# A change to a kernel

A Trainium2 kernel in raw Bass. Each change is traced through the code before it is run; then its result is given, and at the end why.

## The inputs

From the reference program:

~~~python
kernel_name = 'mk_xattn_ffn_d2_seqx_r8_806e46'
~~~

The reference program's inputs, by name, type and shape:

~~~text
x: float32 [4, 256, 256]
itok_BxS_13_99985: int32 [4, 256]
ctx_2048: float32 [4, 256, 256]
mask_BxS2_bk0: bool [4, 256]
L0_ffn_gate_w: float32 [32, 256]
L0_ffn_w11: float32 [32, 128, 256]
L0_ffn_w33: float32 [32, 128, 256]
L0_ffn_w22: float32 [32, 256, 128]
L0_ffn_sw1: float32 [256, 256]
L0_ffn_sw2: float32 [256, 256]
L0_ffn_sw3: float32 [256, 256]
L1_ffn_router_w: float32 [256, 8]
L1_ffn_gate_up_w: float32 [8, 256, 256]
L1_ffn_down_w: float32 [8, 128, 256]
L1_ffn_shared_gate_w: float32 [256, 128]
L1_ffn_shared_up_w: float32 [256, 128]
L1_ffn_shared_down_w: float32 [128, 256]
~~~

## The kernel

This version passes the check below. Parts that the changes do not touch are left out, as marked.

~~~python
from contextlib import ExitStack
import concourse.bass as bass
from concourse import mybir
P = 128
F32 = mybir.dt.float32
F32R = mybir.dt.float32r
I32 = mybir.dt.int32
U32 = mybir.dt.uint32
U8 = mybir.dt.uint8
ALU = mybir.AluOpType
ACT = mybir.ActivationFunctionType
AX_X = mybir.AxisListType.X
EPS = 1e-5
# ... lines 14 to 17 left out
def block_kernel(nc, x_in, tok_in, ctx_in, ctxT_in, mask_in, gate0_in, w0_in, gate1_in, w1_in, out):
    B, S, D = x_in.shape
    T = B * S
    NT = T // P
    HW = T // 2
    TH = NT // 2
    NP = NT // 2
    C = D // P
    NEX, M = ctx_in.shape[:2]
    FC = M // P
    NA = NEX * FC
    U = [w0_in.shape[0], w1_in.shape[0]]
    E = [gate0_in.shape[2], gate1_in.shape[2]]
    SH = [U[0] - E[0], U[1] - E[1]]
    BK = [1, 3]
    GU = 4 * P
    WC = GU + D
# ... lines 35 to 39 left out
    with ExitStack() as stack:
        def sb(name, shape, dt=F32):
            return stack.enter_context(nc.sbuf_tensor(name, shape, dt))
        def sem(name):
            return stack.enter_context(nc.semaphore(name))
        ps = stack.enter_context(nc.psum_tensor("ps", [P, 8, HW], F32))
        def gate_bank(b):
            return ps[:, 2 * b, :]
        def up_bank(b):
            return ps[:, 2 * b + 1, :]
        def y_bank(c, h):
            return ps[:, 4 + 2 * c + h, :]
        def half(h):
            return slice(HW * h, HW * h + HW)
# ... lines 54 to 58 left out
        yT = sb("yT", [P, C, T])
        stats = sb("stats", [P, NT, 6])
        meanvar = sb("meanvar", [P, NT, 2])
        veps = sb("veps", [P, NT])
        rstd = sb("rstd", [P, NT])
        shift = sb("shift", [P, NT])
        neghalf = sb("neghalf", [P, 2])
        warm = sb("warm", [P, 2])
        ident = sb("ident", [P, P])
        ctx_sb = sb("ctx_sb", [P, NEX, FC, D])
# ... lines 69 to 76 left out
        w_hi = sb("w_hi", [P, 2, WC], F32R)
        w_lo = sb("w_lo", [P, 2, WC], F32R)
# ... lines 79 to 116 left out
        escale = sb("escale", [P, NT])
        ex = yT[:, :, :].rearrange("p c n -> p (c n)").rearrange("p (t m) -> p t m", m=M)
        exT = sb("exT", [P, NT, FC, P])
# ... lines 120 to 126 left out
        y_evac = [sem(f"y_evac{k}") for k in range(5)]
        y_turned = [sem(f"y_turned{k}") for k in range(5)]
        x_new = [sem(f"x_new{k}") for k in range(5)]
        st_done = [sem(f"st_done{k}") for k in range(4)]
        mv_done = [sem(f"mv_done{k}") for k in range(4)]
        ve_done = [sem(f"ve_done{k}") for k in range(4)]
        rs_done = [sem(f"rs_done{k}") for k in range(4)]
        sh_done = [sem(f"sh_done{k}") for k in range(4)]
# ... lines 135 to 139 left out
        hT_done = [sem(f"hT_done{k}") for k in range(4)]
        gu_done = [sem(f"gu_done{j}") for j in range(3)]
        sil_done = [sem(f"sil_done{j}") for j in range(3)]
        prod_done = [sem(f"prod_done{j}") for j in range(3)]
        act_done = [sem(f"act_done{j}") for j in range(3)]
        act_hi_done = [sem(f"act_hi_done{j}") for j in range(3)]
        act_lo_done = [sem(f"act_lo_done{j}") for j in range(3)]
        down_done = [sem(f"down_done{j}") for j in range(3)]
        gated_done = sem("gated_done")
        w_loaded = [[sem(f"w_loaded{l}_{s}") for s in range(2)] for l in range(2)]
        c_loaded = [[sem(f"c_loaded{l}_{s}") for s in range(2)] for l in range(2)]
        wgu_hi = [sem(f"wgu_hi{l}") for l in range(2)]
        wgu_lo = [sem(f"wgu_lo{l}") for l in range(2)]
        wdn_hi = [sem(f"wdn_hi{l}") for l in range(2)]
        wdn_lo = [sem(f"wdn_lo{l}") for l in range(2)]
# ... lines 155 to 161 left out
        e_done, eT_done, eT_copied, pv_done = sem("e_done"), sem("eT_done"), sem("eT_copied"), sem("pv_done")
        rec_done, escale_done = sem("rec_done"), sem("escale_done")
# ... lines 164 to 171 stand in the diff
            def load_x(p):
                sp.dma_start(x[:, 2 * p:2 * p + 2, :], x_v[:, 2 * p:2 * p + 2, :]).then_inc(x_loaded[p], 16)
# ... lines 174 to 178 left out
            def load_w_again(l, n, s):
                sp.wait_ge(wgu_lo[l], n - 1)
                sp.wait_ge(wdn_lo[l], n - 1)
                load_w(l, n, s)
            def load_c(l, n, s):
                sp.wait_ge(act_done[l + 1], 2 * n - 2)
# ... lines 185 to 228 left out
            for p in range(NP):
                sp.wait_ge(x_new[4], p + 1)
                sp.dma_start(out_v[:, 2 * p:2 * p + 2, :], x[:, 2 * p:2 * p + 2, :]).then_inc(stored, 16)
            sp.wait_ge(stored, 16 * NP)
        @block.gpsimd
        def _(pool):
            pool.memset(neghalf[:, :], -0.5).then_inc(neghalf_ready, 1)
            pool.memset(ident[:, :], 0.0).then_inc(ident_zero, 1)
            pool.wait_ge(ident_zero, 1)
            pool.affine_select(out=ident[:, :], in_=ident[:, :], compare_op=ALU.not_equal, fill=1.0,
# ... lines 239 to 282 stand in the diff
                a.wait_ge(w_loaded[l][s], 16 * q + 16)
                if reuse:
                    a.wait_ge(gu_done[l + 1], 4 * q + 2 * s - 2)
                a.activation(w_hi[:, s, 0:GU], w_raw[:, s, 0:GU], ACT.Copy).then_inc(wgu_hi[l], 1)
            def round_down(l, q, s, reuse=True):
# ... lines 288 to 298 stand in the diff
                a.activation(hn[:, t, :], x[:, t, :], ACT.Identity, bias=shift[:, t:t + 1],
                             scale=rstd[:, t:t + 1]).then_inc(h_odd[k], 1)
            def turned_hi(k, h):
                a.wait_ge(h_turned[k], h + 1)
                for c in range(C):
                    a.activation(hT_hi[:, c, half(h)], y_bank(c, h), ACT.Copy).then_inc(hi_done[k], 1)
            def turned_whole(k, h):
                a.wait_ge(h_turned[k], h + 1)
                for c in range(C):
                    a.activation(hT[:, c, half(h)], y_bank(c, h), ACT.Copy).then_inc(hT_done[k], 1)
            def turned_both(k, h):
                turned_whole(k, h)
                for c in range(C):
                    a.wait_ge(hT_done[k], 2 * h + c + 1)
                    a.activation(hT_hi[:, c, half(h)], hT[:, c, half(h)], ACT.Copy).then_inc(hi_done[k], 1)
            def silu(j, g, b, src, fresh=False):
                if not fresh:
                    a.wait_ge(act_done[j], g - 1)
                a.activation(sil[:, b, :], src, ACT.Silu).then_inc(sil_done[j], 1)
            def silu_gate(j, g, b, fresh=False):
                a.wait_ge(gu_done[j], g + 1)
                silu(j, g, b, gate_bank(b), fresh)
            def silu_gated(g, b):
                a.wait_ge(gated_done, g - 2 * SH[1] + 1)
                silu(2, g, b, gated[:, b, :])
            def round_act(j, g, b, n, s, h, reuse=True):
                a.wait_ge(act_done[j], g + 1)
# ... lines 326 to 335 stand in the diff
                        silu_gated(2 * n + h, h)
                    else:
# ... lines 338 to 343 stand in the diff
            a.wait_ge(neghalf_ready, 1)
            a.activation(warm[:, :], neghalf[:, :], ACT.Silu)
            norm_odd(0, 0)
            round_ctxT(0)
            norm_odd(0, 1)
            turned_hi(0, 0)
# ... lines 350 to 370 stand in the diff
            turned_both(1, 1)
            silu_gate(1, 0, 0, fresh=True)
            silu_gate(1, 1, 1, fresh=True)
            a.wait_ge(logits_done[0], 1)
            a.activation(scores[:, :, :], y_bank(1, 0)[:, 0:NT * E[0]].rearrange("p (t e) -> p t e", e=E[0]),
                         ACT.Sigmoid).then_inc(scores_done[0], 1)
            round_act(1, 0, 0, 0, 0, 0, False)
            round_act(1, 1, 1, 1, 1, 0, False)
            silu_gate(1, 2, 0)
            silu_gate(1, 3, 1)
            round_gate_up(0, 1, 0)
            round_down(0, 0, 1, False)
            round_act(1, 2, 0, 0, 0, 1, False)
            round_act(1, 3, 1, 1, 1, 1, False)
# ... lines 385 to 410 stand in the diff
                if i in (5, 7, 9):
                    norm_odd(3, (i - 5) // 2)
                if i == 8:
                    turned_both(3, 0)
            norm_odd(3, 3)
            turned_both(3, 1)
            silu_gate(2, 0, 0, fresh=True)
            a.wait_ge(logits_done[1], 1)
            a.activation(scores[:, :, 0:E[1]], y_bank(1, 0)[:, 0:NT * E[1]].rearrange("p (t e) -> p t e", e=E[1]),
                         ACT.Copy).then_inc(scores_done[1], 1)
            round_act(2, 0, 0, 0, 0, 0, False)
            a.wait_ge(route[1], NT)
            a.activation(probs[:, :, :], top_v[:, :, 0:TOP_K1], ACT.Sigmoid).then_inc(probs_done, 1)
            silu_gate(2, 1, 1, fresh=True)
            round_act(2, 1, 1, 0, 0, 1, False)
            round_gate_up(1, 1, 0)
            round_down(1, 0, 1, False)
            silu_gated(2, 0)
# ... lines 429 to 446 stand in the diff
                        v.wait_ge(x_loaded[p], 16)
                    else:
                        v.wait_ge(x_new[k], t + 1 if k == 3 else p + 1)
                    v.bn_stats(stats[:, t, :], x[:, t, :]).then_inc(st_done[k], 1)
                for t in (2 * p, 2 * p + 1):
                    v.wait_ge(st_done[k], t + 1)
                    v.bn_aggr(meanvar[:, t, :], stats[:, t, :]).then_inc(mv_done[k], 1)
            def norm_even(k, p):
                t = 2 * p
                v.wait_ge(rs_done[k], p + 1)
                v.tensor_scalar(hn[:, t, :], x[:, t, :], meanvar[:, t, 0:1], rstd[:, t:t + 1],
                                ALU.subtract, ALU.mult).then_inc(h_even[k], 1)
            def turned_lo(k, h):
                for c in range(C):
                    v.wait_ge(hi_done[k], 2 * h + c + 1)
                    v.tensor_tensor(hT_lo[:, c, half(h)], y_bank(c, h) if k == 0 else hT[:, c, half(h)],
                                    hT_hi[:, c, half(h)].bitcast(F32),
                                    ALU.subtract).then_inc(lo_done[k], 1)
            def rest_gate_up(l, n, s):
                v.wait_ge(wgu_hi[l], n + 1)
                v.tensor_tensor(w_lo[:, s, 0:GU], w_raw[:, s, 0:GU], w_hi[:, s, 0:GU].bitcast(F32),
                                ALU.subtract).then_inc(wgu_lo[l], 1)
            def rest_down(l, n, s):
                v.wait_ge(wdn_hi[l], n + 1)
                v.tensor_tensor(w_lo[:, s, GU:WC], w_raw[:, s, GU:WC], w_hi[:, s, GU:WC].bitcast(F32),
                                ALU.subtract).then_inc(wdn_lo[l], 1)
            def plain(j, g, b, fresh=False):
                v.wait_ge(sil_done[j], g + 1)
                if not fresh:
                    v.wait_ge(act_lo_done[j], g - 1)
                v.tensor_tensor(act[:, b, :], sil[:, b, :], up_bank(b), ALU.mult).then_inc(act_done[j], 1)
            def times_prob(g, b, s, h):
                v.wait_ge(gu_done[2], g + 1)
                v.tensor_tensor(gated[:, b, :], gate_bank(b), coef[:, s, half(h)], ALU.mult).then_inc(gated_done, 1)
            def times_up(j, g, b, up):
                v.wait_ge(sil_done[j], g + 1)
                v.tensor_tensor(prod[:, b, :], sil[:, b, :], up, ALU.mult).then_inc(prod_done[j], 1)
            def times_coef(l, g, b, s, h):
                v.wait_ge(prod_done[l + 1], g - 2 * SH[l] + 1)
# ... lines 486 to 512 stand in the diff
                                ALU.subtract).then_inc(ctx_lo_done, 1)
            moments(0, 0)
            moments(0, 1)
            norm_even(0, 0)
            norm_even(0, 1)
            rest_ctxT(0)
            moments(0, 2)
            moments(0, 3)
# ... lines 521 to 524 left out
            for h in range(2):
                v.tensor_scalar(ge1[:, half(h)], tok[:, half(h)], float(PER_EXPERT), None, ALU.is_ge)\
                 .then_inc(ge_done, 1)
                if h == 1:
                    turned_lo(0, 1)
                v.wait_ge(ge_done, 3 * h + 1)
                v.scalar_tensor_tensor(ge2[:, half(h)], tok[:, half(h)], float(2 * PER_EXPERT), ge1[:, half(h)],
                                       ALU.is_ge, ALU.add).then_inc(ge_done, 1)
                v.wait_ge(ge_done, 3 * h + 2)
# ... lines 534 to 542 stand in the diff
                v.wait_ge(prod_done[0], g + 1)
                if g >= 2:
# ... lines 545 to 571 stand in the diff
            v.tensor_copy(iota_f[:, :], iota_i[:, :]).then_inc(route[0], 1)
            v.wait_ge(scores_done[0], 1)
# ... lines 574 to 590 left out
            v.tensor_reduce(g_in[:, :, :], g_eq[:, :, :, :], AX_X, ALU.add).then_inc(route[0], 1)
# ... lines 592 to 596 left out
            v.tensor_tensor(si_v, sc_v, g_in[:, :, :].unsqueeze(3).to_broadcast(four), ALU.mult).then_inc(route[0], 1)
            v.tensor_scalar(gmax[:, :, :], g_in[:, :, :], -1.0, None, ALU.add).then_inc(route[0], 1)
            v.wait_ge(route[0], 23)
# ... lines 600 to 607 stand in the diff
            for t in range(NT):
                v.wait_ge(route[0], 25 + t)
# ... lines 610 to 612 left out
            v.tensor_reduce(w_sum[:, :], top_v[:, :, 0:TOP_K0], AX_X, ALU.add).then_inc(route[0], 1)
# ... lines 614 to 627 left out
            v.tensor_tensor(tied[:, :, :], tied[:, :, :], behind[:, :, :], ALU.mult).then_inc(route[0], 1)
            v.wait_ge(route[0], 48)
            v.tensor_tensor(at_least[:, :, :], at_least[:, :, :], tied[:, :, :], ALU.subtract).then_inc(route[0], 1)
            v.wait_ge(route[0], 49)
            v.tensor_tensor(ctok[0][:, :, :], at_least[:, :, :], s_in[:, :, :], ALU.mult).then_inc(route[0], 1)
# ... lines 633 to 650 stand in the diff
                    v.wait_ge(s_done, i + 1)
                    v.scalar_tensor_tensor(sc1[:, i, :], ps[:, i % 2, 0:M], -float(D) ** -0.5, mask_f[:, b, :],
                                           ALU.mult, ALU.mult).then_inc(sc1_done, 1)
                    v.wait_ge(sc1_done, i + 1)
# ... lines 655 to 661 stand in the diff
                if i >= 3 and i - 3 < NT:
                    t = i - 3
                    p = t // 2
                    if t % 2 == 0:
                        v.wait_ge(e_done, t + 2)
                        v.reciprocal(erec[:, t:t + 2], esum[:, t:t + 2]).then_inc(rec_done, 1)
                        v.wait_ge(rec_done, p + 1)
                        v.tensor_scalar(escale[:, t:t + 2], erec[:, t:t + 2], valid[:, p:p + 1], None,
# ... lines 670 to 676 stand in the diff
                if i in (5, 7, 9, 11):
                    norm_even(3, (i - 5) // 2)
                if i == 9:
                    turned_lo(3, 0)
            turned_lo(3, 1)
            plain(2, 0, 0, fresh=True)
# ... lines 683 to 697 left out
            v.tensor_tensor(e_w[:, :, :, :], e_eq[:, :, :, :], probs[:, :, :].unsqueeze(2).to_broadcast(four),
                            ALU.mult).then_inc(route[1], 1)
            v.wait_ge(route[1], 2 * NT + 3)
            v.wait_ge(zeroed, 1)
            v.tensor_reduce(ctok[1][:, :, 0:E[1]], e_w[:, :, :, :], AX_X, ALU.add).then_inc(route[1], 1)
            v.wait_ge(route[1], 2 * NT + 4)
            v.transpose(ctrn[1][:, :, :].rearrange("p t e -> p (t e)"),
                        ctok[1][:, :, :].rearrange("p t e -> p (t e)")).then_inc(ctrn_done[1], 1)
# ... lines 706 to 734 stand in the diff
                    else:
                        pe.wait_ge(h_odd[k], t // 2 + 1)
                    for c in range(C):
# ... lines 738 to 745 stand in the diff
                        w = slice(o + P * c, o + P * c + P)
# ... lines 747 to 756 stand in the diff
                    w = slice(P * c, P * c + P)
                    mm = split_product(y_bank(c, h), w_h[:, w], w_l[:, w], act_hi[:, s, h, :], act_lo[:, s, h, :],
                                       first, last)
                mm.then_inc(down_done[j], 1)
            def unit_down(l, n, s, groups=None, first=False):
                pe.wait_ge(wdn_lo[l], n + 1)
# ... lines 763 to 774 stand in the diff
                    for c in range(C):
                        mm = pe.matmul(y_bank(1, 0)[:, E[l] * t:E[l] * t + E[l]], hT[:, c, P * t:P * t + P],
                                       gate[l][:, c, :], start=(c == 0), stop=(c == C - 1))
                if h == 1:
                    mm.then_inc(logits_done[l], 1)
            pe.wait_ge(ident_ready, 1)
            turn_norm(0, 0)
            def hidden(g, n, h):
                e, f = n // FC, n % FC
                if f == 0:
                    pe.wait_ge(ctx_lo_done, e + 1)
# ... lines 786 to 799 stand in the diff
            hidden(1, 1, 0)
# ... lines 801 to 830 stand in the diff
            with pe.Fori(2, U[0] // 2 - 1) as q:
# ... lines 832 to 843 stand in the diff
                if t >= 2:
                    pe.wait_ge(sc1_done, t - 1)
                for c in range(C):
                    mm = pe.matmul(ps[:, t % 2, 0:M], hT[:, c, P * t:P * t + P], ctxT_sb[:, t // 2, c, :],
                                   start=(c == 0), stop=(c == C - 1))
                mm.then_inc(s_done, 1)
            def turn_exp(t):
# ... lines 851 to 853 left out
                for c in range(FC):
                    mm = pe.transpose(ps[:, 2 + t % 2, P * c:P * c + P], ex[:, t, P * c:P * c + P], ident[:, :])
# ... lines 856 to 900 stand in the diff
    import numpy as np
# ... lines 902 to 906 left out
    def units(gate, up, down):
# ... lines 908 to 946 left out
~~~

## The check

Each version is built for the chip and then run in the instruction-level simulator with its race detector on. The run must end, and the outputs must be finite and agree with the reference within bounds. A version can fail by a data race, a semaphore race, a deadlock, NaN or inf, wrong values, a read of memory that it has not written, or a refusal by the build. The simulator fills memory that was never written with NaN and refuses most reads of bytes that still belong to an earlier tile. The race detector takes semaphore waits and drains, with what follows from them, as order. Queue order serves between TensorE's matmuls and transposes, except in the row-tile case below; on another engine it does not order a compute instruction's write after an earlier compute instruction's read, whatever the distance. It also counts as data races, when nothing orders them, two engines on one PSUM bank and 32-partition quadrant, reads included; two matmuls from different row tiles of one tiling mode into one bank and quadrant; and two Pool instructions in which different Q7 cores both read or both write the same 16 partitions, the cores being counted from each operand's start partition. A wait on an engine's compute instruction covers its earlier compute instructions. Most reads of SBUF or PSUM bytes last written under another tensor's name are refused, padding included.

## Change 1, to the kernel above

~~~diff
--- before.py
+++ after.py
@@ -164,8 +164,13 @@
         stored = sem("stored")
         x_v = x_in.rearrange("b s d -> (b s) d").rearrange("(t p) d -> p t d", p=P)
         out_v = out.rearrange("b s d -> (b s) d").rearrange("(t p) d -> p t d", p=P)
+        UNIT_FIRST = [(0, 0), (0, 1), (1, 0), (1, 1)]
         HALF_FIRST = [(0, 0), (1, 0), (0, 1), (1, 1)]
-        UNIT_FIRST = [(0, 0), (0, 1), (1, 0), (1, 1)]
+        def last_groups(n_units):
+            return [(2 * n_units - 4 + i, n_units - 2 + u, h) for i, (u, h) in enumerate(HALF_FIRST)]
+        a_groups = [(i, u, h) for i, (u, h) in enumerate(HALF_FIRST)]
+        a_groups += [(2 * n + h, n, h) for n in range(2, NA - 2) for h in range(2)]
+        a_groups += last_groups(NA)
         block = stack.enter_context(nc.Block())
         @block.sync
         def _(sp):
@@ -239,44 +244,53 @@
                                base=0, pattern=[[-1, P]], channel_multiplier=1).then_inc(ident_ready, 1)
             pool.iota(iota_i[:, :], pattern=[[1, E[0]]], base=0, channel_multiplier=0).then_inc(iota_ready, 1)
             pool.wait_ge(neghalf_ready, 1)
-            def inverse_std(k):
-                for p in range(NP):
-                    r = slice(2 * p, 2 * p + 2)
-                    pool.wait_ge(mv_done[k], 2 * p + 2)
-                    pool.tensor_scalar(veps[:, r], meanvar[:, r, 1], EPS, None, ALU.add).then_inc(ve_done[k], 1)
-                    pool.wait_ge(ve_done[k], p + 1)
-                    pool.tensor_tensor(rstd[:, r], veps[:, r], neghalf[:, :], ALU.pow).then_inc(rs_done[k], 1)
-                    pool.wait_ge(rs_done[k], p + 1)
-                    t = 2 * p + 1
-                    pool.tensor_scalar(shift[:, t:t + 1], meanvar[:, t, 0:1], rstd[:, t:t + 1], -1.0,
-                                       ALU.mult, ALU.mult).then_inc(sh_done[k], 1)
+            def inverse_std(k, p):
+                r = slice(2 * p, 2 * p + 2)
+                pool.wait_ge(mv_done[k], 2 * p + 2)
+                pool.tensor_scalar(veps[:, r], meanvar[:, r, 1], EPS, None, ALU.add).then_inc(ve_done[k], 1)
+                pool.wait_ge(ve_done[k], p + 1)
+                pool.tensor_tensor(rstd[:, r], veps[:, r], neghalf[:, :], ALU.pow).then_inc(rs_done[k], 1)
+                pool.wait_ge(rs_done[k], p + 1)
+                t = 2 * p + 1
+                pool.tensor_scalar(shift[:, t:t + 1], meanvar[:, t, 0:1], rstd[:, t:t + 1], -1.0,
+                                   ALU.mult, ALU.mult).then_inc(sh_done[k], 1)
             def split_act(j, g, b, n, s, h, reuse):
                 pool.wait_ge(act_hi_done[j], g + 1)
                 if reuse:
                     pool.wait_ge(down_done[j], 2 * n + h - 3)
                 pool.tensor_tensor(act_lo[:, s, h, :], act[:, b, :], act_hi[:, s, h, :].bitcast(F32),
                                    ALU.subtract).then_inc(act_lo_done[j], 1)
-            inverse_std(0)
-            for g in range(2 * NA):
-                n, h = HALF_FIRST[g] if g < 4 else (g // 2, g % 2)
+            for p in range(NP):
+                inverse_std(0, p)
+            for g, n, h in a_groups[:-1]:
                 split_act(0, g, g % 2, n, n % 2, h, n >= 2)
-            inverse_std(1)
-            for g, (n, h) in enumerate(HALF_FIRST):
-                split_act(1, g, g % 2, n, n, h, False)
-            with pool.Fori(1, U[0] // 2) as q:
-                for s in range(2):
-                    for h in range(2):
-                        split_act(1, 4 * q + 2 * s + h, h, 2 * q + s, s, h, True)
-            inverse_std(2)
-            inverse_std(3)
-            for g, (n, h) in enumerate(UNIT_FIRST):
-                split_act(2, g, g % 2, n, n, h, False)
-            with pool.Fori(1, U[1] // 2) as q:
-                for s in range(2):
-                    for h in range(2):
-                        split_act(2, 4 * q + 2 * s + h, h, 2 * q + s, s, h, True)
-            for h in range(2):
-                split_act(2, 2 * U[1] - 2 + h, h, U[1] - 1, 0, h, True)
+            inverse_std(1, 0)
+            inverse_std(1, 1)
+            split_act(0, 2 * NA - 1, 1, NA - 1, 1, 1, True)
+            inverse_std(1, 2)
+            inverse_std(1, 3)
+            for l in range(2):
+                j = l + 1
+                for g, (n, h) in enumerate(UNIT_FIRST if l else HALF_FIRST):
+                    split_act(j, g, g % 2, n, n, h, False)
+                with pool.Fori(1, (U[l] - 1) // 2) as q:
+                    for s in range(2):
+                        for h in range(2):
+                            split_act(j, 4 * q + 2 * s + h, h, 2 * q + s, s, h, True)
+                if l == 1:
+                    split_act(j, 2 * U[l] - 6, 0, U[l] - 3, 0, 0, True)
+                    split_act(j, 2 * U[l] - 5, 1, U[l] - 3, 0, 1, True)
+                for g, n, h in last_groups(U[l])[:-1]:
+                    split_act(j, g, g % 2, n, n % 2, h, True)
+                if l == 0:
+                    inverse_std(2, 0)
+                    inverse_std(2, 1)
+                split_act(j, 2 * U[l] - 1, 1, U[l] - 1, (U[l] - 1) % 2, 1, True)
+                if l == 0:
+                    inverse_std(2, 2)
+                    inverse_std(2, 3)
+                    for p in range(NP):
+                        inverse_std(3, p)
         @block.scalar
         def _(a):
             def round_gate_up(l, q, s, reuse=True):
@@ -288,11 +302,10 @@
                 if reuse:
                     a.wait_ge(down_done[l + 1], 4 * q + 2 * s - 2)
                 a.activation(w_hi[:, s, GU:WC], w_raw[:, s, GU:WC], ACT.Copy).then_inc(wdn_hi[l], 1)
-            def evac_y(k, j, units):
-                for h in range(2):
-                    a.wait_ge(down_done[j], 2 * units - 2 + 2 * h)
-                    for c in range(C):
-                        a.activation(yT[:, c, half(h)], y_bank(c, h), ACT.Copy).then_inc(y_evac[k], 1)
+            def evac_y(k, j, units, h):
+                a.wait_ge(down_done[j], 2 * units - 2 + 2 * h)
+                for c in range(C):
+                    a.activation(yT[:, c, half(h)], y_bank(c, h), ACT.Copy).then_inc(y_evac[k], 1)
             def norm_odd(k, p):
                 t = 2 * p + 1
                 a.wait_ge(sh_done[k], p + 1)
@@ -326,10 +339,9 @@
                 if reuse:
                     a.wait_ge(down_done[j], 2 * n + h - 3)
                 a.activation(act_hi[:, s, h, :], act[:, b, :], ACT.Copy).then_inc(act_hi_done[j], 1)
-            def step(l, q, s, more=True):
+            def step(l, q, s):
                 n = 2 * q + s
-                if more:
-                    round_gate_up(l, q + s, 1 - s)
+                round_gate_up(l, q + s, 1 - s)
                 round_down(l, q, s)
                 for h in range(2):
                     if l == 1:
@@ -338,6 +350,32 @@
                         silu_gate(1, 2 * n + h, h)
                 for h in range(2):
                     round_act(l + 1, 2 * n + h, h, n, s, h)
+            def tail(l):
+                j, k, N = l + 1, BK[l] + 1, U[l]
+                g0 = 2 * N - 4
+                round_gate_up(l, (N - 1) // 2, (N - 1) % 2)
+                round_down(l, (N - 2) // 2, N % 2)
+                groups = last_groups(N)
+                for first in (0, 2):
+                    if first == 2:
+                        round_down(l, (N - 1) // 2, (N - 1) % 2)
+                        evac_y(k, j, N, 0)
+                    for g, n, h in groups[first:first + 2]:
+                        if l == 1:
+                            silu_gated(g, g % 2)
+                        else:
+                            silu_gate(j, g, g % 2)
+                        if first == 2:
+                            if g == g0 + 3 and k < 4:
+                                norm_odd(k, 0)
+                            round_act(j, g, g % 2, n, n % 2, h)
+                    if first == 0:
+                        for g, n, h in groups[0:2]:
+                            round_act(j, g, g % 2, n, n % 2, h)
+                if k < 4:
+                    norm_odd(k, 1)
+                    turned_whole(k, 0)
+                evac_y(k, j, N, 1)
             def round_ctxT(e):
                 a.wait_ge(ctxT_loaded[e], 16)
                 a.activation(ctxT_hi[:, e, :, :], ctxT_sb[:, e, :, :], ACT.Copy).then_inc(ctx_hi_done, 1)
@@ -350,21 +388,27 @@
             norm_odd(0, 2)
             norm_odd(0, 3)
             turned_hi(0, 1)
-            for g in range(0, 2 * NA, 2):
-                for b in range(2):
-                    a.wait_ge(gu_done[0], g + b + 1)
-                    silu(0, g + b, b, ps[:, (g + b) % 4, :], fresh=(g == 0))
+            def silu_a(g):
+                a.wait_ge(gu_done[0], g + 1)
+                silu(0, g, g % 2, ps[:, g % 4, :], fresh=(g < 2))
+            for g in range(0, 2 * NA - 2, 2):
+                silu_a(g)
+                silu_a(g + 1)
                 if g % 4 == 0 and g // 4 + 1 < NEX:
                     round_ctxT(g // 4 + 1)
-                for b in range(2):
-                    n, h = HALF_FIRST[g + b] if g < 4 else (g // 2, b)
-                    round_act(0, g + b, b, n, n % 2, h, n >= 2)
+                for i, n, h in a_groups[g:g + 2]:
+                    round_act(0, i, i % 2, n, n % 2, h, n >= 2)
             round_gate_up(0, 0, 0, False)
             round_down(0, 0, 0, False)
             round_gate_up(0, 0, 1, False)
-            evac_y(1, 0, NA)
+            silu_a(2 * NA - 2)
+            silu_a(2 * NA - 1)
+            evac_y(1, 0, NA, 0)
+            round_act(0, 2 * NA - 2, 0, NA - 2, 0, 1)
+            round_act(0, 2 * NA - 1, 1, NA - 1, 1, 1)
             norm_odd(1, 0)
             norm_odd(1, 1)
+            evac_y(1, 0, NA, 1)
             turned_both(1, 0)
             norm_odd(1, 2)
             norm_odd(1, 3)
@@ -385,26 +429,23 @@
             with a.Fori(1, U[0] // 2 - 1) as q:
                 for s in range(2):
                     step(0, q, s)
-            step(0, U[0] // 2 - 1, 0)
-            step(0, U[0] // 2 - 1, 1, more=False)
-            evac_y(2, 1, U[0])
-            norm_odd(2, 0)
-            norm_odd(2, 1)
-            turned_whole(2, 0)
-            norm_odd(2, 2)
-            norm_odd(2, 3)
-            turned_whole(2, 1)
+            tail(0)
             for i in range(NT + 2):
                 if i < NT:
                     a.wait_ge(sc2_done, i + 1)
                     a.activation(ex[:, i, :], sc2[:, i, :], ACT.Exp, bias=negmax[:, i:i + 1], scale=-1.0,
                                  accum_out=esum[:, i:i + 1]).then_inc(e_done, 1)
+                if i == 0:
+                    norm_odd(2, 2)
+                    norm_odd(2, 3)
                 if i >= 1 and i - 1 < NT:
                     t = i - 1
                     a.wait_ge(eT_done, t + 1)
                     a.activation(exT[:, t, :, :], ps[:, 2 + t % 2, 0:M].rearrange("p (c q) -> p c q", c=FC),
                                  ACT.Copy).then_inc(eT_copied, 1)
                 if i == 1:
+                    turned_whole(2, 1)
+                if i == 3:
                     round_gate_up(1, 0, 0, False)
                     round_down(1, 0, 0, False)
                     round_gate_up(1, 0, 1, False)
@@ -429,18 +470,19 @@
             silu_gated(3, 1)
             round_act(2, 2, 0, 1, 1, 0, False)
             round_act(2, 3, 1, 1, 1, 1, False)
-            with a.Fori(1, U[1] // 2) as q:
+            with a.Fori(1, (U[1] - 1) // 2) as q:
                 for s in range(2):
                     step(1, q, s)
-            step(1, U[1] // 2, 0, more=False)
-            evac_y(4, 2, U[1])
+            step(1, (U[1] - 3) // 2, 0)
+            tail(1)
         @block.vector
         def _(v):
             v.memset(ctok[1][:, :, :], 0.0).then_inc(zeroed, 1)
             def add_pair(k, p):
                 v.wait_ge(y_turned[k], p + 1)
                 v.tensor_tensor(x[:, 2 * p:2 * p + 2, :], x[:, 2 * p:2 * p + 2, :],
-                                ps[:, p, :].rearrange("p (t d) -> p t d", d=D), ALU.add).then_inc(x_new[k], 1)
+                                y_bank(p % 2, p // 2).rearrange("p (t d) -> p t d", d=D),
+                                ALU.add).then_inc(x_new[k], 1)
             def moments(k, p):
                 for t in (2 * p, 2 * p + 1):
                     if k == 0:
@@ -486,27 +528,44 @@
                 v.wait_ge(act_lo_done[l + 1], g - 1)
                 v.tensor_tensor(act[:, b, :], prod[:, b, :], coef[:, s, half(h)], ALU.mult)\
                  .then_inc(act_done[l + 1], 1)
-            def unit(l, q, s, last=False):
+            def routed(l, groups):
+                if l == 1:
+                    for i, (g, q, s, h) in enumerate(groups):
+                        v.wait_ge(c_loaded[1][s], 16 * q + 16 * s)
+                        times_prob(g, i, s, h)
+                for i, (g, q, s, h) in enumerate(groups):
+                    times_up(l + 1, g, i, up_bank(i))
+                for i, (g, q, s, h) in enumerate(groups):
+                    if l == 0:
+                        v.wait_ge(c_loaded[0][s], 16 * q)
+                    times_coef(l, g, i, s, h)
+            def last_routed(l, i):
+                g, n, h = last_groups(U[l])[i]
+                q, s, b = n // 2, n % 2, g % 2
+                if l == 1:
+                    times_prob(g, b, s, h)
+                times_up(l + 1, g, b, up_bank(b))
+                times_coef(l, g, b, s, h)
+            def step(l, q, s):
                 n = 2 * q + s
-                v.wait_ge(c_loaded[l][s], 16 * q + 16 * l * s)
-                if l == 1:
-                    for h in range(2):
-                        times_prob(2 * n + h, h, s, h)
-                if last:
-                    for h in range(2):
-                        times_up(l + 1, 2 * n + h, h, up_bank(h))
-                        times_coef(l, 2 * n + h, h, s, h)
-                else:
-                    for h in range(2):
-                        times_up(l + 1, 2 * n + h, h, up_bank(h))
-                    for h in range(2):
-                        times_coef(l, 2 * n + h, h, s, h)
-            def step(l, q, s, more=True):
-                n = 2 * q + s
-                if more:
-                    rest_gate_up(l, n + 1, 1 - s)
+                rest_gate_up(l, n + 1, 1 - s)
                 rest_down(l, n, s)
-                unit(l, q, s, last=not more)
+                routed(l, [(2 * n + h, q, s, h) for h in range(2)])
+            def tail(l):
+                k, N = BK[l] + 1, U[l]
+                rest_gate_up(l, N - 1, (N - 1) % 2)
+                rest_down(l, N - 2, N % 2)
+                routed(l, [(g, n // 2, n % 2, h) for g, n, h in last_groups(N)[0:2]])
+                rest_down(l, N - 1, (N - 1) % 2)
+                last_routed(l, 2)
+                for p in range(2):
+                    add_pair(k, p)
+                    if k < 4:
+                        moments(k, p)
+                last_routed(l, 3)
+                if k < 4:
+                    norm_even(k, 0)
+                    norm_even(k, 1)
             def rest_ctxT(e):
                 v.wait_ge(ctx_hi_done, e + 1)
                 v.tensor_tensor(ctxT_lo[:, e, :, :], ctxT_sb[:, e, :, :], ctxT_hi[:, e, :, :].bitcast(F32),
@@ -534,9 +593,8 @@
                 v.scalar_tensor_tensor(eid[:, half(h)], tok[:, half(h)], float(3 * PER_EXPERT), ge2[:, half(h)],
                                        ALU.is_ge, ALU.add).then_inc(ge_done, 1)
             v.wait_ge(ge_done, 6)
-            for g in range(2 * NA):
+            def masked(g, n, h):
                 b = g % 2
-                n, h = HALF_FIRST[g] if g < 4 else (g // 2, b)
                 times_up(0, g, b, ps[:, g % 4, :])
                 if g % 4 == 1 and g // 4 + 1 < NEX:
                     rest_ctxT(g // 4 + 1)
@@ -545,27 +603,27 @@
                     v.wait_ge(act_lo_done[0], g - 1)
                 v.scalar_tensor_tensor(act[:, b, :], eid[:, half(h)], float(n // FC), prod[:, b, :],
                                        ALU.is_equal, ALU.mult).then_inc(act_done[0], 1)
+            for g, n, h in a_groups[:-2]:
+                masked(g, n, h)
             rest_gate_up(0, 0, 0)
             rest_down(0, 0, 0)
             rest_gate_up(0, 1, 1)
-            def boundary(k, split):
-                add_pair(k, 0)
-                moments(k, 0)
-                add_pair(k, 1)
-                moments(k, 1)
-                norm_even(k, 0)
-                norm_even(k, 1)
-                add_pair(k, 2)
-                moments(k, 2)
-                if split:
-                    turned_lo(k, 0)
-                add_pair(k, 3)
-                moments(k, 3)
-                norm_even(k, 2)
-                norm_even(k, 3)
-                if split:
-                    turned_lo(k, 1)
-            boundary(1, True)
+            masked(*a_groups[-2])
+            masked(*a_groups[-1])
+            add_pair(1, 0)
+            moments(1, 0)
+            add_pair(1, 1)
+            moments(1, 1)
+            norm_even(1, 0)
+            norm_even(1, 1)
+            add_pair(1, 2)
+            moments(1, 2)
+            turned_lo(1, 0)
+            add_pair(1, 3)
+            moments(1, 3)
+            norm_even(1, 2)
+            norm_even(1, 3)
+            turned_lo(1, 1)
             plain(1, 0, 0, fresh=True)
             plain(1, 1, 1, fresh=True)
             v.wait_ge(iota_ready, 1)
@@ -600,8 +658,6 @@
             v.tensor_tensor(ca_v, si_v, gmax[:, :, :].unsqueeze(3).to_broadcast(four), ALU.add).then_inc(route[0], 1)
             plain(1, 2, 0)
             rest_gate_up(0, 2, 0)
-            plain(1, 3, 1)
-            rest_down(0, 1, 1)
             v.wait_ge(route[0], 24)
             for t in range(NT):
                 v.max(top_v[:, t, :], s_cand[:, t, :]).then_inc(route[0], 1)
@@ -633,18 +689,20 @@
             v.wait_ge(route[0], 50)
             v.transpose(ctrn[0][:, :, :].rearrange("p t e -> p (t e)"),
                         ctok[0][:, :, :].rearrange("p t e -> p (t e)")).then_inc(ctrn_done[0], 1)
+            plain(1, 3, 1)
+            rest_down(0, 1, 1)
             with v.Fori(1, U[0] // 2 - 1) as q:
                 for s in range(2):
                     step(0, q, s)
-            step(0, U[0] // 2 - 1, 0)
-            step(0, U[0] // 2 - 1, 1, more=False)
             v.wait_ge(mask_loaded, 16)
             v.tensor_copy(mask_f[:, :, :], mask_w[:, :, :].bitcast(U8)).then_inc(mask_ready, 1)
             v.wait_ge(mask_ready, 1)
             v.tensor_scalar(mask_big[:, :, :], mask_f[:, :, :], -1.0, -MASKED, ALU.add, ALU.mult).then_inc(mask_ready, 1)
-            boundary(2, False)
             v.tensor_reduce(valid[:, :], mask_f[:, :, :], AX_X, ALU.max).then_inc(mask_ready, 1)
             v.wait_ge(mask_ready, 3)
+            tail(0)
+            add_pair(2, 2)
+            moments(2, 2)
             for i in range(NT + 4):
                 if i < NT:
                     b = i // 2
@@ -655,7 +713,13 @@
                     v.tensor_tensor_reduce(out=sc2[:, i, :], in0=sc1[:, i, :], in1=mask_big[:, b, :], scale=1.0,
                                            scalar=3e38, op0=ALU.add, op1=ALU.min,
                                            accum_out=negmax[:, i:i + 1]).then_inc(sc2_done, 1)
-                if i == 2:
+                if i == 0:
+                    add_pair(2, 3)
+                    moments(2, 3)
+                    norm_even(2, 2)
+                if i == 1:
+                    norm_even(2, 3)
+                if i == 4:
                     rest_gate_up(1, 0, 0)
                     rest_down(1, 0, 0)
                     rest_gate_up(1, 1, 1)
@@ -670,7 +734,7 @@
                                         ALU.mult).then_inc(escale_done, 1)
                         v.wait_ge(escale_done, p + 1)
                     v.wait_ge(pv_done, t + 1)
-                    v.scalar_tensor_tensor(x[:, t, :], ps[:, 5 + 2 * (t % 2), 0:D], escale[:, t:t + 1], x[:, t, :],
+                    v.scalar_tensor_tensor(x[:, t, :], y_bank(t % 2, t // TH)[:, 0:D], escale[:, t:t + 1], x[:, t, :],
                                            ALU.mult, ALU.add).then_inc(x_new[3], 1)
                     if t % 2 == 1:
                         moments(3, p)
@@ -706,29 +770,32 @@
             plain(2, 1, 1, fresh=True)
             rest_gate_up(1, 2, 0)
             rest_down(1, 1, 1)
-            unit(1, 0, 1)
-            with v.Fori(1, U[1] // 2) as q:
+            routed(1, [(2 + h, 0, 1, h) for h in range(2)])
+            with v.Fori(1, (U[1] - 1) // 2) as q:
                 for s in range(2):
                     step(1, q, s)
-            step(1, U[1] // 2, 0, more=False)
-            for p in range(NP):
-                add_pair(4, p)
+            step(1, (U[1] - 3) // 2, 0)
+            tail(1)
+            add_pair(4, 2)
+            add_pair(4, 3)
         @block.tensor
         def _(pe):
             def split_product(dst, w_h, w_l, m_h, m_l, start, stop):
                 pe.matmul(dst, w_h, m_h, start=start, stop=False)
                 pe.matmul(dst, w_h, m_l, start=False, stop=False)
                 return pe.matmul(dst, w_l, m_h, start=False, stop=stop)
-            def turn_sums(k):
-                for t in range(NT):
-                    if t % TH == 0:
-                        pe.wait_ge(y_evac[k], 2 * (t // TH + 1))
+            def turn_sums(k, h):
+                pe.wait_ge(y_evac[k], 2 * h + 2)
+                for t in range(TH * h, TH * h + TH):
+                    p = t // 2
                     for c in range(C):
-                        mm = pe.transpose(ps[:, t // 2, D * (t % 2) + P * c:D * (t % 2) + P * c + P],
-                                          yT[:, c, P * t:P * t + P], ident[:, :])
+                        at = D * (t % 2) + P * c
+                        mm = pe.transpose(y_bank(p % 2, h)[:, at:at + P], yT[:, c, P * t:P * t + P], ident[:, :])
                     if t % 2 == 1:
                         mm.then_inc(y_turned[k], 1)
             def turn_norm(k, h):
+                if k in (1, 2):
+                    pe.wait_ge(x_new[k], 2 * h + 2)
                 for t in range(TH * h, TH * h + TH):
                     if t % 2 == 0:
                         pe.wait_ge(h_even[k], t // 2 + 1)
@@ -738,8 +805,10 @@
                         mm = pe.transpose(y_bank(c, h)[:, P * (t % TH):P * (t % TH) + P],
                                           hn[:, t, P * c:P * c + P], ident[:, :])
                 mm.then_inc(h_turned[k], 1)
-            def gate_up(l, g, b, s, h, fresh=False):
-                if not fresh:
+            def gate_up(l, g, b, s, h, before="routed"):
+                if before == "routed":
+                    pe.wait_ge(prod_done[l + 1], g - 1 - 2 * SH[l])
+                elif before == "shared":
                     pe.wait_ge(act_done[l + 1], g - 1)
                 for o, dst in ((0, gate_bank(b)), (2 * P, up_bank(b))):
                     for c in range(C):
@@ -747,10 +816,10 @@
                         mm = split_product(dst, w_hi[:, s, w], w_lo[:, s, w], hT_hi[:, c, half(h)],
                                            hT_lo[:, c, half(h)], c == 0, c == C - 1)
                 mm.then_inc(gu_done[l + 1], 1)
-            def unit_up(l, n, s):
+            def unit_up(l, n, s, before="routed"):
                 pe.wait_ge(wgu_lo[l], n + 1)
                 for h in range(2):
-                    gate_up(l, 2 * n + h, h, s, h)
+                    gate_up(l, 2 * n + h, h, s, h, before)
             def down(j, g, s, h, w_h, w_l, first=False, last=False):
                 pe.wait_ge(act_lo_done[j], g + 1)
                 for c in range(C):
@@ -763,12 +832,32 @@
                 for h in range(2):
                     down(l + 1, 2 * n + h if groups is None else groups.index((n, h)), s, h,
                          w_hi[:, s, GU:WC], w_lo[:, s, GU:WC], first)
-            def last_downs(l):
-                pe.wait_ge(wdn_lo[l], U[l])
-                for h in range(2):
-                    for n in (U[l] - 2, U[l] - 1):
-                        s = n % 2
-                        down(l + 1, 2 * n + h, s, h, w_hi[:, s, GU:WC], w_lo[:, s, GU:WC], last=(n == U[l] - 1))
+            def tail(l):
+                j, k, N = l + 1, BK[l] + 1, U[l]
+                groups = last_groups(N)
+                def up(i):
+                    g, n, h = groups[i]
+                    gate_up(l, g, g % 2, n % 2, h)
+                def down_last(i):
+                    g, n, h = groups[i]
+                    s = n % 2
+                    down(j, g, s, h, w_hi[:, s, GU:WC], w_lo[:, s, GU:WC], last=(n == N - 1))
+                pe.wait_ge(wgu_lo[l], N)
+                up(0)
+                up(1)
+                unit_down(l, N - 3, (N - 3) % 2)
+                pe.wait_ge(wdn_lo[l], N - 1)
+                down_last(0)
+                pe.wait_ge(wdn_lo[l], N)
+                down_last(1)
+                up(2)
+                turn_sums(k, 0)
+                up(3)
+                down_last(2)
+                if k < 4:
+                    turn_norm(k, 0)
+                down_last(3)
+                turn_sums(k, 1)
             def logits(l, h):
                 pe.wait_ge(hT_done[BK[l]], 2 * h + 2)
                 for t in range(TH * h, TH * h + TH):
@@ -786,14 +875,14 @@
                 if g < 4:
                     pe.wait_ge(lo_done[0], 2 * h + 2)
                 if g >= 4:
-                    pe.wait_ge(act_done[0], g - 3)
+                    pe.wait_ge(prod_done[0], g - 3)
                 for c in range(C):
                     w = slice(P * f, P * f + P)
                     mm = split_product(ps[:, g % 4, :], ctxT_hi[:, e, c, w], ctxT_lo[:, e, c, w],
                                        hT_hi[:, c, half(h)], hT_lo[:, c, half(h)], c == 0, c == C - 1)
                 mm.then_inc(gu_done[0], 1)
             def down_a(n, h):
-                g = HALF_FIRST.index((n, h)) if n < 2 else 2 * n + h
+                g = [i for i, u, w in a_groups if (u, w) == (n, h)][0]
                 e, f = n // FC, n % FC
                 down(0, g, n % 2, h, ctxT_hi[:, e, f, :], ctxT_lo[:, e, f, :], n == 0, n == NA - 1)
             hidden(0, 0, 0)
@@ -801,30 +890,39 @@
             turn_norm(0, 1)
             hidden(2, 0, 1)
             hidden(3, 1, 1)
-            for n in range(2, NA):
+            for n in range(2, NA - 2):
                 for h in range(2):
                     hidden(2 * n + h, n, h)
                 for h in range(2):
                     down_a(n - 2, h)
-            for h in range(2):
-                for n in (NA - 2, NA - 1):
+            hidden(*a_groups[-4])
+            hidden(*a_groups[-3])
+            for n in (NA - 4, NA - 3):
+                for h in range(2):
                     down_a(n, h)
-            turn_sums(1)
+            down_a(NA - 2, 0)
+            down_a(NA - 1, 0)
+            hidden(*a_groups[-2])
+            hidden(*a_groups[-1])
+            turn_sums(1, 0)
+            down_a(NA - 2, 1)
+            down_a(NA - 1, 1)
+            turn_sums(1, 1)
             turn_norm(1, 0)
             pe.wait_ge(wgu_lo[0], 2)
             pe.wait_ge(gates_loaded, 32)
             pe.wait_ge(lo_done[1], 2)
-            gate_up(0, 0, 0, 0, 0, fresh=True)
+            gate_up(0, 0, 0, 0, 0, before=None)
+            logits(0, 0)
             turn_norm(1, 1)
-            logits(0, 0)
-            gate_up(0, 1, 1, 1, 0, fresh=True)
+            gate_up(0, 1, 1, 1, 0, before=None)
             logits(0, 1)
             pe.wait_ge(lo_done[1], 4)
-            gate_up(0, 2, 0, 0, 1)
-            gate_up(0, 3, 1, 1, 1)
+            gate_up(0, 2, 0, 0, 1, "shared")
+            gate_up(0, 3, 1, 1, 1, "shared")
             pe.wait_ge(scores_done[0], 1)
             unit_down(0, 0, 0, HALF_FIRST, first=True)
-            unit_up(0, 2, 0)
+            unit_up(0, 2, 0, "shared")
             unit_down(0, 1, 1, HALF_FIRST)
             unit_up(0, 3, 1)
             unit_down(0, 2, 0)
@@ -832,12 +930,7 @@
                 for s in range(2):
                     unit_up(0, 2 * q + s, s)
                     unit_down(0, 2 * q - 1 + s, 1 - s)
-            unit_up(0, U[0] - 2, 0)
-            unit_down(0, U[0] - 3, 1)
-            unit_up(0, U[0] - 1, 1)
-            last_downs(0)
-            turn_sums(2)
-            turn_norm(2, 0)
+            tail(0)
             pe.wait_ge(ctx_loaded, 16)
             def score(t):
                 pe.wait_ge(hT_done[2], 2 * (t // TH) + 2)
@@ -856,45 +949,46 @@
                 mm.then_inc(eT_done, 1)
             def readout(t):
                 pe.wait_ge(eT_copied, t + 1)
-                if t == 0:
-                    pe.wait_ge(hT_done[2], 4)
-                if t >= 2:
+                if t % TH == 0:
+                    pe.wait_ge(hT_done[2], 2 * (t // TH) + 2)
+                if t % TH >= 2:
                     pe.wait_ge(x_new[3], t - 1)
                 for c in range(FC):
-                    mm = pe.matmul(ps[:, 5 + 2 * (t % 2), 0:D], exT[:, t, c, :], ctx_sb[:, t // 2, c, :],
+                    mm = pe.matmul(y_bank(t % 2, t // TH)[:, 0:D], exT[:, t, c, :], ctx_sb[:, t // 2, c, :],
                                    start=(c == 0), stop=(c == FC - 1))
                 mm.then_inc(pv_done, 1)
             score(0)
             score(1)
-            turn_norm(2, 1)
             for t in range(2, NT + 3):
                 if t < NT:
                     score(t)
                 if t - 2 < NT and t >= 2:
                     turn_exp(t - 2)
+                if t == 2:
+                    turn_norm(2, 1)
                 if t >= 3:
                     readout(t - 3)
                 if t == NT:
                     turn_norm(3, 0)
             pe.wait_ge(wgu_lo[1], 1)
             pe.wait_ge(lo_done[3], 2)
-            gate_up(1, 0, 0, 0, 0, fresh=True)
+            gate_up(1, 0, 0, 0, 0, before=None)
             pe.wait_ge(x_new[3], NT)
             turn_norm(3, 1)
             logits(1, 0)
             pe.wait_ge(lo_done[3], 4)
+            gate_up(1, 1, 1, 0, 1, before=None)
             logits(1, 1)
-            gate_up(1, 1, 1, 0, 1, fresh=True)
-            unit_up(1, 1, 1)
+            unit_up(1, 1, 1, "shared")
             pe.wait_ge(scores_done[1], 1)
             unit_down(1, 0, 0, first=True)
-            with pe.Fori(1, U[1] // 2) as q:
+            with pe.Fori(1, (U[1] - 1) // 2) as q:
                 for s in range(2):
                     unit_up(1, 2 * q + s, s)
                     unit_down(1, 2 * q - 1 + s, 1 - s)
-            unit_up(1, U[1] - 1, 0)
-            last_downs(1)
-            turn_sums(4)
+            unit_up(1, U[1] - 3, 0)
+            unit_down(1, U[1] - 4, 1)
+            tail(1)
 def kernel(x, itok_BxS_13_99985, ctx_2048, mask_BxS2_bk0, L0_ffn_gate_w, L0_ffn_w11, L0_ffn_w33, L0_ffn_w22,
            L0_ffn_sw1, L0_ffn_sw2, L0_ffn_sw3, L1_ffn_router_w, L1_ffn_gate_up_w, L1_ffn_down_w,
            L1_ffn_shared_gate_w, L1_ffn_shared_up_w, L1_ffn_shared_down_w):
~~~

### Trace

1. Hunks in order.
- Setup: `last_groups(n)` and `a_groups` reorder the last four groups half-first.
- Pool: `inverse_std` per pair; `split_act` loop bound becomes `(U[l] - 1) // 2`, followed by explicit groups.
- ACT: `evac_y` per half, `step` without `more`, new `tail`, phase A by `silu_a`; `norm_odd(2, 2)` and `norm_odd(2, 3)` move into the attention loop; last loop bound `(U[1] - 1) // 2`.
- DVE: `add_pair` reads `y_bank(p % 2, p // 2)`; `routed`, `last_routed`, `tail`; masks precede the tail; same last loop bound.
- PE: `turn_sums(k, h)` into y banks; `gate_up` waits on `prod_done` for routed groups; `tail`; readout to y banks; same last loop bound.

2. Do the half-first tails share y banks safely? `y_bank(c, h)` is bank 4 + 2c + h. Half 0 is banks 4 and 6, half 1 banks 5 and 7. `down_last(0)` and `down_last(1)` finish half 0. `evac_y(k, j, N, 0)` waits `down_done` ≥ 2N-2, which is all 2N-4 earlier downs plus these two. `turn_sums(k, 0)` waits `y_evac` ≥ 2 before it overwrites banks 4 and 6, and `add_pair` p = 0, 1 reads banks 4, 6 after `y_turned`. `turn_norm(k, 0)` waits `x_new[k]` ≥ 2. Meanwhile `down_last(2)` writes banks 5, 7 only. The banks hold together.

3. Is `prod_done` enough for reuse of a gate or up bank? For group g the wait is `prod_done` ≥ g-1-2·SH, that is, `times_up` of group g-2 has ended. That instruction waited `sil_done` ≥ g-1, so the gate read, or `times_prob` for l = 1, came before it. The `prod` buffer itself is rewritten after `sil_done` ≥ g+1, and `silu` waited `act_done` ≥ g-1. The count closes, provided groups are issued in increasing g.

4. Is g increasing? Take layer 0. The old code ended with `step(0, U[0] // 2 - 1, 0)` and `(…, 1)`, after `Fori(1, U[0] // 2 - 1)`. The units must run to U[0]-1, so U[0] is even and the upper bound of `Fori` is exclusive. The old Pool loop `Fori(1, U[0] // 2)` agrees, ending at unit U[0]-1. In the new code Pool's `(U[0] - 1) // 2` is U[0]/2 - 1, last q = U[0]/2 - 2, last unit U[0]-3, then `last_groups`. PE, ACT and DVE keep `U[0] // 2 - 1`, and `tail(0)` handles units U[0]-2 and U[0]-1. Layer 0 is complete, without a repeat.

5. Layer 1. The old PE code ran `Fori(1, U[1] // 2)` and then `unit_up(1, U[1] - 1, 0)`. Slot 0 belongs to an even unit, so U[1] is odd; call it N. The old loop ended at q = (N-1)/2 - 1 = (N-3)/2, units N-3 and N-2, leaving N-1. With N odd, the new bound `(U[1] - 1) // 2` equals `U[1] // 2`. The loop is therefore exactly as long as before, and its last trip still does N-3 and N-2. An example: N = 17 gives bound 8, last q = 7, units 14 and 15.

6. What follows the loop now? PE has `unit_up(1, U[1] - 3, 0)`, unit 14, then `unit_down(1, U[1] - 4, 1)`, unit 13, then `tail(1)`, whose groups are units 15 and 16. So units 14 and 15 are issued a second time. ACT and DVE have `step(1, (U[1] - 3) // 2, 0)`, also unit 14 again; Pool repeats `split_act(j, 2 * U[l] - 6, …)`, group 28. All four engines agree on the repetition, so the question is whether the waits, written as absolute values, still order anything.

7. PE with N = 17. The last trip issues `unit_up(1, 15, 1)` (groups 30, 31 in gate and up banks 0 to 3) and `unit_down(1, 14, 0)`, which waits `act_lo_done[2]` ≥ 29 and 30, groups 28 and 29 only. Then `unit_up(1, 14, 0)` waits `wgu_lo[1]` ≥ 15, already met, and group 28 waits `prod_done[2]` ≥ 27 - 2·SH. That was met when group 26 was multiplied. Nothing makes it wait for group 30. Its matmuls write `gate_bank(0)` and `up_bank(0)`, while DVE's `times_prob(30, …)` reads `gate_bank(0)` and `times_up` reads `up_bank(0)`. DVE's reads wait for PE's earlier `gu_done`, but PE's new write has no wait for those reads. That is PSUM access by two engines on one bank with no order.

8. A second place, on the weights. In the last loop step (n = 15) ACT rounds unit 16 and brings `wgu_hi[1]` to 17. After the loop ACT's `step` runs `round_gate_up(1, 8 - 1 + 0, 1)`, rewriting `w_hi[:, 1, 0:GU]`. DVE's matching `rest_gate_up(1, 15, 1)` waits `wgu_hi[1]` ≥ 16, already met, and reads the same bytes. Neither waits for the other: a second data race. Slot 0 also holds unit 16 by then, so unit 14's repeat would use other weights, giving wrong sums if the run went on.

9. Could a hang come earlier? The increments overshoot the absolute waits, so waits pass too early rather than never. `w_loaded` and `c_loaded` thresholds for units up to 16 are reached by the loads; lines 185 to 228 of the loads are left out, but the repeated thresholds had already been passed. Deadlock is not suggested. The build sees only legal instructions, as the operands are of the kinds used before.

10. The remaining moves, briefly. Readouts use `y_bank(t % 2, t // TH)`; reuse at `t % TH >= 2` waits `x_new[3]` ≥ t-1, the reader of t-2, and half 1 waits `hT_done[2]` ≥ 4. `turn_norm(2, 1)` waits `x_new[2]` ≥ 4. These hold.

11. Weighing: the uncut layer-1 loop repeats units N-3 and N-2 on PE, ACT, DVE and Pool with waits already met. The first consequence is PE overwriting gate/up banks that DVE still has to read, and the `w_hi` rewrite beside DVE's read. Wrong values would come only after that. The forecast is a data race.

Verdict before the run: it fails with a data race (chance of passing: 4 in 100).

### Result

The version failed with a data race.

~~~text
PsumBankConflict: PSUM bank conflict (core 0): PE WRITE(ps) and the earlier DVE READ(ps) both use PSUM bank 6, partitions 0-31, and nothing orders them: the earlier instruction is DVE instruction #410 and engine PE is only synchronized with DVE instructions through #409.
Prior Instruction I-1555 : DVE TensorScalarPtr wait:S[pv_done]>=4 out=[dt.float32@x_set+768:[[2048, 128], [1, 256]]] in=[dt.float32@ps_set+3072:[[4096, 128], [1, 256]], dt.float32@escale_set+3:[[8, 128], [1, 1]], dt.float32@x_set+768:[[2048, 128], [1, 256]]] op0=AluOpType.mult reverse0=False op1=AluOpType.add reverse1=False apply_transpose=False is_tensor_scalar_addr=False is_scalar_tensor_tensor=True is_tensor_tensor_scan=False negate_second_output=False  update:S[x_new3]++1
Current Instruction I-2628 :  PE Matmult out=[dt.float32@ps_set+3072:[[4096, 128], [1, 128]]] in=[dt.float32@ident_set:[[128, 128], [1, 128]], dt.float32@hn_set+128:[[2048, 128], [1, 128]]] start_tensor_calc=True stop_tensor_calc=True is_transpose=True tile_size=(128, 128) tile_position=(0, 0) 
~~~

## Trying a fix

The DVE line is the readout update of tile 3: `x_set+768`, `pv_done` >= 4, reading `y_bank(1, 0)`, bank 6 (3072 = 6 x 512). The PE line is `turn_norm(3, 0)`, t = 0, c = 1, from `hn_set+128`. It waits only `h_even[3]` >= 1. DVE issues `norm_even(3, 0)` at i = 5, after tile 2's update (#409), while tile 3 (#410) follows at i = 6. Moving readouts from banks 5 and 7 to `y_bank(t % 2, t // TH)` created the conflict; step 10 missed it. `turn_norm(3, 0)` needs `x_new[3]` >= TH; `x_new[3]` counts tiles, so the pair formula for k = 1, 2 does not fit. Steps 5 to 8 also hold: the uncut layer-1 loops repeat units. All four need bound `U // 2 - 1`, keeping the printed steps that follow; layer 0 keeps its count.

~~~diff
--- before.py
+++ after.py
@@ -274,5 +274,5 @@
                 for g, (n, h) in enumerate(UNIT_FIRST if l else HALF_FIRST):
                     split_act(j, g, g % 2, n, n, h, False)
-                with pool.Fori(1, (U[l] - 1) // 2) as q:
+                with pool.Fori(1, U[l] // 2 - 1) as q:
                     for s in range(2):
                         for h in range(2):
@@ -471,5 +471,5 @@
             round_act(2, 2, 0, 1, 1, 0, False)
             round_act(2, 3, 1, 1, 1, 1, False)
-            with a.Fori(1, (U[1] - 1) // 2) as q:
+            with a.Fori(1, U[1] // 2 - 1) as q:
                 for s in range(2):
                     step(1, q, s)
@@ -772,5 +772,5 @@
             rest_down(1, 1, 1)
             routed(1, [(2 + h, 0, 1, h) for h in range(2)])
-            with v.Fori(1, (U[1] - 1) // 2) as q:
+            with v.Fori(1, U[1] // 2 - 1) as q:
                 for s in range(2):
                     step(1, q, s)
@@ -970,4 +970,5 @@
                     readout(t - 3)
                 if t == NT:
+                    pe.wait_ge(x_new[3], TH)
                     turn_norm(3, 0)
             pe.wait_ge(wgu_lo[1], 1)
@@ -983,5 +984,5 @@
             pe.wait_ge(scores_done[1], 1)
             unit_down(1, 0, 0, first=True)
-            with pe.Fori(1, (U[1] - 1) // 2) as q:
+            with pe.Fori(1, U[1] // 2 - 1) as q:
                 for s in range(2):
                     unit_up(1, 2 * q + s, s)
~~~

The new wait covers both half-0 readout reads, and it cannot hang: `readout(3)` precedes it on PE, and DVE's fourth update needs nothing later. With the shorter loops the last trip ends at unit N-4, the printed step does N-3 and `tail(1)` does N-2 and N-1, each once on every engine. The remaining risk is a further fault in the layer-1 tail, which has not yet run, or in a left-out load. A pass is likely. Chance of passing: 85 in 100.

The patched version passed the check.

The pass confirms the five edits together; no run tested the loop bounds alone, and the patched version was not run on a chip. The wait cures the bank fault; it gives up overlap between tile 0's `c = 0` transpose into bank 4 and tile 3's update. "tile 2's update (#409)" is false: `norm_even(3, 0)` and the i = 6 score operations follow that update before #410. "both half-0 readout reads" should be four.

## Why change 1 failed

The deciding rule is the check's: two engines on one PSUM bank and quadrant need an order. A wait for an earlier DVE instruction does not cover a later reader. Before the change the readout banks were 5 and 7, disjoint from the banks of `turn_norm(3, 0)`, and `x_new[3]` ≥ NT guarded `turn_norm(3, 1)`. The Trainium skill's PSUM page says hardware neither arbitrates nor stalls, so on a chip the accesses could collide and the read return wrong data.

The second fault has its own rule: a `Fori` bound is exclusive, and explicit units after a loop must start where its last trip ends.

The trace in hindsight. The trace forecast the right kind of failure from a cause that was not the reported one. Step 5's uncut layer-1 loop is a genuine second fault: with its example N = 17, units 14 and 15 run twice, as step 6 says. The failing run stopped before reaching it, and the patched version lacks it: bound `U[1] // 2 - 1` is 7, so the loop ends at unit 13.

In step 10, "These hold" is true of the waits that it lists but false of "The remaining moves" as a whole: it tests reuse inside the readouts and `turn_norm(2, 1)`, but not `turn_norm(3, 0)`. Step 11's "The first consequence is PE overwriting gate/up banks" concerns the loop and is not the version's first fault, since the attention block comes earlier on PE. Step 9's remark on loads rested on left-out lines.

To carry over. When a change moves a PSUM access to other banks, list the accesses that other engines make to the same bank and quadrant before and after it, reads included, and check that each such pair is ordered. A later writer's waits must cover the last reader of the bank, not just the first.
